# A change to a kernel

A Trainium2 kernel in raw Bass. Each change is traced through the code before it is run; then its result is given, and at the end why.

## The reference

~~~python
import numpy as np
import jax
import jax.numpy as jnp
def _softmax(x, axis=-1):
    return jax.nn.softmax(x, axis=axis)
def _gelu(x):
    return jax.nn.gelu(x, approximate=True)
def _silu(x):
    return jax.nn.silu(x)
def _sigmoid(x):
    return jax.nn.sigmoid(x)
def _layernorm(x, axis=-1, eps=1e-05):
    m = jnp.mean(x, axis=axis, keepdims=True)
    v = jnp.var(x, axis=axis, keepdims=True)
    return (x - m) / jnp.sqrt(v + eps)
def _scatter_add(tgt, idx, src, axis=0):
    return tgt.at[idx].add(src)
def _segment_sum(src, seg, n):
    return jax.ops.segment_sum(src, seg, n)
kernel_name = 'mk_adj_preln_d1_adj_r2_474416'
def setup_inputs(seed: int=0):
    np.random.seed(seed)
    _w = jnp.asarray
    def _rec_inputs():
        import jax
        import jax.numpy as jnp
        _gk = jax.random.key(seed)
        x = -9.806e-05 + 1 * jax.random.normal(jax.random.fold_in(_gk, 1), (4096, 64), jnp.float32)
        _a = jax.random.bernoulli(jax.random.fold_in(_gk, 2), 0.00390625, (4096, 4096))
        _af = _a.astype(jnp.float32)
        adj = _af
        return (x, adj)
    x, adj = _rec_inputs()
    def _L0_gnn_setup():
        import jax, jax.numpy as jnp
        import numpy as np
        N, D_IN, D_OUT = (4096, 64, 64)
        MAX_NEIGH = 100
        DECAY = 0.5
        key = jax.random.key(seed)
        k1, k2, k3, k4 = jax.random.split(key, 4)
        stdv = 1.0 / np.sqrt(D_OUT)
        inputs = {'input': jax.random.normal(k1, (N, D_IN), dtype=jnp.float32), 'adj': jax.random.randint(k2, (N, N), 0, 2).astype(jnp.float32), 'weight': jax.random.uniform(k3, (D_IN, D_OUT), minval=-stdv, maxval=stdv, dtype=jnp.float32), 'bias': jax.random.uniform(k4, (D_OUT,), minval=-stdv, maxval=stdv, dtype=jnp.float32)}
        return inputs
    _L0_gnn_all = _L0_gnn_setup()
    _L0_gnn_in = {k: v for k, v in _L0_gnn_all.items() if k in ('weight', 'bias')}
    del _L0_gnn_all
    return {'x': x, 'adj': adj, 'L0_gnn_weight': _L0_gnn_in['weight'], 'L0_gnn_bias': _L0_gnn_in['bias']}
def reference(x, adj, L0_gnn_weight, L0_gnn_bias):
    import jax
    import jax.numpy as jnp
    def _L0_gnn_ref(input, adj, weight, bias):
        import jax, jax.numpy as jnp
        import numpy as np
        N, D_IN, D_OUT = (4096, 64, 64)
        MAX_NEIGH = 100
        DECAY = 0.5
        support = input @ weight
        mask = (adj != 0).astype(support.dtype)
        rank = jnp.cumsum(mask, axis=1)
        deg = rank[:, -1:]
        k = jnp.minimum(deg, float(MAX_NEIGH))
        pos = rank - (deg - k)
        w = mask * jnp.where(pos > 0, DECAY ** (k - pos), 0.0)
        out = w @ support + bias
        return out
    h = jnp.maximum(_layernorm(x, axis=-1), 0.0)
    x = x + _L0_gnn_ref(h, adj, L0_gnn_weight, L0_gnn_bias)
    return x
_drawn_inputs = setup_inputs
def setup_inputs(seed=0):
    import zlib
    import numpy as np
    out = dict(_drawn_inputs(seed))
    spreads = {}
    factors = {}
    for name, (base, spread) in spreads.items():
        noise = np.random.default_rng([zlib.crc32(name.encode()), seed]).standard_normal(out[name].shape)
        drawn = base * np.exp(spread * noise) if base else spread * noise
        out[name] = jnp.asarray(drawn.astype(out[name].dtype))
    for name, factor in factors.items():
        out[name] = (out[name] * factor).astype(out[name].dtype)
    return out
~~~

## The kernel

This version passes the check below. Lines that stand in the diff are not repeated here, as marked.

~~~python
import concourse.bass as bass
from concourse import mybir
from contextlib import ExitStack
def gnn_decay_kernel(nc, x, adj, weight, bias, out):
    fp32 = mybir.dt.float32
    bf16 = mybir.dt.bfloat16
    fp8 = mybir.dt.float8e3
    i16 = mybir.dt.int16
    u16 = mybir.dt.uint16
    u8 = mybir.dt.uint8
    i8 = mybir.dt.int8
    ALU = mybir.AluOpType
    ACT = mybir.ActivationFunctionType
    AX = mybir.AxisListType
    N, D = x.shape
    P = 128
# ... lines 17 to 24 stand in the diff
    MAX_NEIGH = 100
    STEP = 128.0
    OWN = 128 * STEP
# ... lines 28 to 41 stand in the diff
    SHIFT = FIRST[SIZES.index(2)] % 2
    UNIT_OF = [u for u in range(NU) for _ in range(SIZES[u])]
    TAKEN = [STEPS[u] + (MARKS[u] < SIZES[u]) for u in range(NU)]
    def taken_until(u):
        return sum(TAKEN[v] for v in range(u % FLIGHT, u, FLIGHT))
    def batches_until(u):
        return sum(STEPS[v] // BATCH for v in range(u % FLIGHT, u, FLIGHT) if MARKS[v] < SIZES[v])
    def halved_until(u):
        return sum(2 if CHAINS[v] == 2 else 1 for v in range(u))
    SLOTS = max(STARTS[u] + LAGS[u] + STEPS[u] for u in range(NU))
    adj_t = adj.rearrange("(q n) j -> n q j", n=NT)
    out_t = out.rearrange("(q n) d -> q n d", n=NT)
    ctx = ExitStack()
    with ctx:
        def sb(name, shape, dt):
            return ctx.enter_context(nc.sbuf_tensor(name, shape, dt))
        def pb(name, shape, dt):
            return ctx.enter_context(nc.psum_tensor(name, shape, dt))
        def sem(name):
            return ctx.enter_context(nc.semaphore(name))
        adj_b = sb("adj_b", [P, LOADS, N], bf16)
        masks = sb("masks", [P, RING, N], u8)
        part1 = sb("part1", [P, 2 * P * 2 * 4], u16)
        part2 = sb("part2", [P, 2 * P * 2 * 2], u16)
        sums = sb("sums", [P, SUMS, 2, 2 * P + 1], u16)
        sums_4 = sb("sums_4", [P, 1, 4 * P + 1], u16)
        later = sb("later", [P, SUMS, 2, 2 * P + 1], bf16)
        later_4 = sb("later_4", [P, 1, 4 * P + 1], bf16)
        powers = sb("powers", [P, FLIGHT, max(STEPS) + 1, 4 * P], bf16)
        support = sb("support", [P, T, 3, D], bf16)
        bias_b = sb("bias_b", [P, D], fp32)
# ... lines 73 to 84 stand in the diff
        minus = sb("minus", [P, P], bf16)
        diag_own = sb("diag_own", [P, P], bf16)
        diag_past = sb("diag_past", [P, P], bf16)
        diag_step = sb("diag_step", [P, P], bf16)
# ... lines 89 to 96 stand in the diff
        adj_loaded = [sem(f"adj_loaded{k}") for k in range(LOADS)]
        zeroed = sem("zeroed")
        w2_zeroed = sem("w2_zeroed")
        consts_ready = sem("consts_ready")
        rests_ready = sem("rests_ready")
        sum_ready = sem("sum_ready")
        mean_ready = sem("mean_ready")
        cen_ready = [sem(f"cen_ready{f}") for f in range(2)]
        sq_ready = sem("sq_ready")
# ... lines 106 to 118 stand in the diff
        halved = sem("halved")
        sums_ready = sem("sums_ready")
        later_ready = sem("later_ready")
        chain_ready = [sem(f"chain_ready{c}") for c in range(FLIGHT)]
        powers_ready = [sem(f"powers_ready{c}") for c in range(FLIGHT)]
        floored = [sem(f"floored{c}") for c in range(FLIGHT)]
        weights_ready = [sem(f"weights_ready{c}") for c in range(FLIGHT)]
        acc_ready = [sem(f"acc_ready{a}") for a in range(ACCS)]
        low_added = [sem(f"low_added{a}") for a in range(ACCS)]
# ... lines 128 to 140 stand in the diff
            return of_4 if CHAINS[u] == 4 else of_2[:, u % SUMS, 0:SIZES[u], :]
        block = ctx.enter_context(nc.Block())
        @block.sync
        def _(sp):
            for f in range(2):
                sp.dma_start(half_of(x_sb, f), half_of(x.rearrange("(p t) d -> p t d", t=T), f))\
                  .then_inc(x_loaded[f], 16)
            for u in range(NU):
                sp.wait_ge(rows_done[u % ACCS], u // ACCS + 1)
                rows = slice(FIRST[u], FIRST[u] + SIZES[u])
                sp.dma_start(out_t[:, rows, :], x_sb[:, rows, :]).then_inc(stored, 16)
            sp.wait_ge(stored, 16 * NU)
# ... lines 153 to 179 stand in the diff
        def _(act):
            act.wait_ge(w2_zeroed, 2)
            act.dma_start(w2[0:D, 0:D], weight).then_inc(weight_loaded, 16)
            act.dma_start(w2[D:2 * D, D:2 * D], weight).then_inc(weight_loaded, 16)
# ... lines 184 to 205 stand in the diff
                    u = UNIT_OF[n - RING]
                    act.wait_ge(chain_ready[u % FLIGHT], taken_until(u) + TAKEN[u])
                at = slice(j * N // PIECES, (j + 1) * N // PIECES)
                nc.scalar.activation(masks[:, (n + SHIFT) % RING, at].bitcast(i8), adj_b[:, n % LOADS, at],
                                     ACT.Sign).then_inc(signs_ready, 1)
            def weigh(u, b):
                c = u % FLIGHT
# ... lines 213 to 249 stand in the diff
                            weigh(u, g - STARTS[u])
# ... lines 251 to 256 stand in the diff
                if n in SIGNED:
                    dve.wait_ge(signs_ready, PIECES * (1 + sum(m < n for m in SIGNED)))
                    two = masks[:, (n + SHIFT) % RING, :].bitcast(u16)
                    nc.vector.tensor_scalar(two, two, 0x0101, None, ALU.bitwise_and).then_inc(mask_ready, 1)
                    return
                dve.wait_ge(adj_loaded[n % LOADS], 16 * (n // LOADS + 1))
                if n >= RING:
                    u = UNIT_OF[n - RING]
                    dve.wait_ge(chain_ready[u % FLIGHT], taken_until(u) + TAKEN[u])
                nc.vector.tensor_scalar(masks[:, (n + SHIFT) % RING, :], adj_b[:, n % LOADS, :], 0.0, 1.0,
                                        ALU.not_equal, ALU.mult).then_inc(mask_ready, 1)
            def halve(u, ins, outs, length, done):
                at = ins.rearrange("q (c t) -> q c t", t=2 * length)
                return nc.vector.tensor_tensor(outs, at[:, :, 0:length],
                                               at[:, :, length:2 * length], ALU.add).then_inc(done, 1)
            def halve_1(u):
                n, k = FIRST[u], SIZES[u]
                at = (n + SHIFT) % RING
                dve.wait_ge(mask_ready, n + k)
                halve(u, masks[:, at:at + k, :].rearrange("q k n -> q (k n)").bitcast(u16),
                      part1[:, 0:k * N // 4].rearrange("q (c t) -> q c t", t=STEPS[u] // 4), STEPS[u] // 4, halved)
            def halve_2(u):
                if CHAINS[u] == 4:
                    return
                k = SIZES[u]
                dve.wait_ge(halved, halved_until(u) + 1)
                halve(u, part1[:, 0:k * N // 4], part2[:, 0:k * N // 8].rearrange("q (c t) -> q c t", t=STEPS[u] // 8),
                      STEPS[u] // 8, halved)
            def halve_3(u):
                k, h = SIZES[u], CHAINS[u]
                dve.wait_ge(halved, halved_until(u + 1))
                if u == 0:
                    dve.wait_ge(rests_ready, 2)
                if u >= SUMS:
                    dve.wait_ge(later_ready, FIRST[u - SUMS + 1])
                at = (part2[:, 0:k * N // 8] if h == 2 else part1[:, 0:k * N // 4])\
                    .rearrange("q (k c t) -> q k c t", k=k, t=2)
                nc.vector.tensor_tensor(runs_of(sums, sums_4, u)[:, :, 0:h * P], at[:, :, :, 0], at[:, :, :, 1],
                                        ALU.add).then_inc(sums_ready, 1)
            def scan(u, k):
                dve.wait_ge(sums_ready, u + 1)
                if k == 0 and u >= SUMS:
                    dve.wait_ge(chain_ready[(u - SUMS) % FLIGHT], taken_until(u - SUMS) + 1)
                two = runs_of(sums, sums_4, u)[:, k, :].bitcast(u8).rearrange("q (r e) -> q e r", e=2)
                nc.vector.tensor_tensor_scan(runs_of(later, later_4, u)[:, k, ::-1], two[:, 0, ::-1], two[:, 1, ::-1],
                                             (OWN + STEP) / STEP if k < MARKS[u] else 0.0,
                                             ALU.add, ALU.add).then_inc(later_ready, 1)
            def floor(u, j):
                c = u % FLIGHT
                first, last = BATCH * j + (1 if j else 0), BATCH * j + BATCH
                dve.wait_ge(powers_ready[c], taken_until(u) + last + 1)
                bits = powers[:, c, first:last + 1, plain(u)].bitcast(i16)
                nc.vector.tensor_scalar(bits, bits, STEP, None, ALU.max).then_inc(floored[c], 1)
            def differ(u, j):
                c = u % FLIGHT
                dve.wait_ge(floored[c], batches_until(u) + j + 1)
                before = powers[:, c, BATCH * j:BATCH * j + BATCH, plain(u)]
                after = powers[:, c, BATCH * j + 1:BATCH * j + BATCH + 1, plain(u)]
                nc.vector.tensor_tensor(before, before, after, ALU.subtract).then_inc(weights_ready[c], 1)
            def parts_of(u):
                return acc[u % ACCS][:, 0:SIZES[u] * 3 * D].rearrange("q (k s d) -> q k s d", s=3, d=D)
            def rows_of(u):
# ... lines 319 to 324 stand in the diff
                dve.wait_ge(low_added[u % ACCS], u // ACCS + 1)
                nc.vector.tensor_tensor(sum_b[:, u % ACCS, 0:SIZES[u], :], parts_of(u)[:, :, 1, :], sum_a[:, u % ACCS, 0:SIZES[u], :],
                                        ALU.add).then_inc(middle_added[u % ACCS], 1)
            def add_high(u):
                dve.wait_ge(middle_added[u % ACCS], u // ACCS + 1)
                nc.vector.tensor_tensor(rows_of(u), parts_of(u)[:, :, 0, :], sum_b[:, u % ACCS, 0:SIZES[u], :],
                                        ALU.add).then_inc(rows_done[u % ACCS], 1)
            def row_sums(f):
                dve.wait_ge(x_loaded[f], 16)
                nc.vector.reduce_sum(per_row(row_sum, f), half_of(x_sb, f), AX.X).then_inc(sum_ready, 1)
            def means(f):
                dve.wait_ge(sum_ready, f + 1)
                nc.vector.tensor_scalar(per_row(mean, f), per_row(row_sum, f), 1.0 / D, None,
                                        ALU.mult).then_inc(mean_ready, 1)
            def center(f):
# ... lines 340 to 351 stand in the diff
                nc.vector.reciprocal(rough[:, :], std[:, :]).then_inc(ln_step, 1)
                dve.wait_ge(ln_step, 2)
                nc.vector.tensor_tensor(newton_a[:, :], rough[:, :], rough[:, :], ALU.mult).then_inc(ln_step, 1)
                dve.wait_ge(ln_step, 3)
                nc.vector.tensor_tensor(newton_b[:, :], newton_a[:, :], var_eps[:, :], ALU.mult).then_inc(ln_step, 1)
                dve.wait_ge(ln_step, 4)
                nc.vector.tensor_scalar(newton_c[:, :], newton_b[:, :], -0.5 * SCALE, 1.5 * SCALE,
# ... lines 359 to 424 stand in the diff
                        add_low(u)
                    if g == done + 1:
                        add_middle(u)
                    if g == done + 2:
                        add_high(u)
                for u in range(NU):
                    if MARKS[u] < SIZES[u] and g - STARTS[u] in range(BATCH + 1, STEPS[u] + 2, BATCH):
                        differ(u, (g - STARTS[u] - 1) // BATCH - 1)
# ... lines 433 to 461 stand in the diff
                c, hs = u % FLIGHT, CHAINS[u]
# ... lines 463 to 468 stand in the diff
                        at = (k * hs + h) * P
                        last = nc.tensor.matmul(chain[c][:, at:at + P], behind[:, hs - 1 - h], diag_base[:, :],
                                                start=(k + h == 0), stop=False, skip_group_check=True)
                if MARKS[u] < SIZES[u]:
                    last.then_inc(chain_ready[c], 1)
            def count(u, s, k, h):
                c = u % FLIGHT
                t = T - 1 - STEPS[u] * h - s
                at = (k * CHAINS[u] + h) * P
                marked = k < MARKS[u]
                n = FIRST[u] + k
                if s and marked:
                    nc.tensor.matmul(chain[c][:, at:at + P], column(n, t + 1), diag_past[:, :],
                                     start=False, stop=False, skip_group_check=True)
                return nc.tensor.matmul(chain[c][:, at:at + P], column(n, t),
                                        diag_own[:, :] if marked else diag_step[:, :],
                                        start=False, stop=True, skip_group_check=True)
            def product(u, s, k, h):
                t = T - 1 - STEPS[u] * h - s
                at = (k * CHAINS[u] + h) * P
                return nc.tensor.matmul(acc[u % ACCS][:, k * 3 * D:(k + 1) * 3 * D],
                                        powers[:, u % FLIGHT, s + 1 if k < MARKS[u] else s, at:at + P],
                                        support[:, t, :, :].rearrange("p s d -> p (s d)"),
                                        start=(s == 0 and k == 0 and h == 0),
# ... lines 493 to 500 stand in the diff
                    pe.wait_ge(powers_ready[c], taken_until(u) + s + 1)
                elif s % BATCH == 0:
                    pe.wait_ge(weights_ready[c], batches_until(u) + s // BATCH + 1)
            def counted(u, s):
                c = u % FLIGHT
                if MARKS[u] < SIZES[u]:
                    pe.wait_ge(powers_ready[c], taken_until(u) + s + 1)
# ... lines 508 to 538 stand in the diff
                    if u is not None and g == STARTS[u]:
                        base(u)
                        u = None
                    for v in vs:
                        before_products(v, g - STARTS[v] - LAGS[v])
                    if u is not None:
                        counted(u, g - STARTS[u] - 1)
                    for i in range(4):
                        for v in vs:
                            if i < SIZES[v] * CHAINS[v]:
                                last = product(v, g - STARTS[v] - LAGS[v], i // CHAINS[v], i % CHAINS[v])
                                if i + 1 == SIZES[v] * CHAINS[v] and g - STARTS[v] - LAGS[v] == STEPS[v] - 1:
                                    last.then_inc(acc_ready[v % ACCS], 1)
                        if u is not None and i < SIZES[u] * CHAINS[u]:
# ... lines 553 to 558 stand in the diff
    import concourse.bacc as bacc
    from concourse import mybir as mb
    from concourse.bass_utils import run_bass_kernel_spmd
    nc = bacc.Bacc("TRN2", target_bir_lowering=False, num_devices=1)
    arrays, args = {}, []
    for name in _INS:
        a = np.ascontiguousarray(inputs[name])
        arrays[f"in_{name}"] = a
        args.append(nc.dram_tensor(f"in_{name}", a.shape, mb.dt.from_np(a.dtype), kind="ExternalInput").ap())
    shape = inputs["x"].shape
    args.append(nc.dram_tensor("out_0", shape, mb.dt.float32, kind="ExternalOutput").ap())
    gnn_decay_kernel(nc, *args)
    r = run_bass_kernel_spmd(nc, [arrays], core_ids=[0])
    return r.results[0]["out_0"]
~~~

## The check

Each version is built for the chip and then run in the instruction-level simulator with its race detector on. The run must end, and the outputs must be finite and agree with the reference within bounds. A version can fail by a data race, a semaphore race, a deadlock, NaN or inf, wrong values, a read of memory that it has not written, or a refusal by the build. The simulator fills memory that was never written with NaN and refuses most reads of bytes that still belong to an earlier tile. The race detector takes semaphore waits and drains, with what follows from them, as order. Queue order serves between TensorE's matmuls and transposes, except in the row-tile case below; on another engine it does not order a compute instruction's write after an earlier compute instruction's read, whatever the distance. It also counts as data races, when nothing orders them, two engines on one PSUM bank and 32-partition quadrant, reads included; two matmuls from different row tiles of one tiling mode into one bank and quadrant; and two Pool instructions in which different Q7 cores both read or both write the same 16 partitions, the cores being counted from each operand's start partition. A wait on an engine's compute instruction covers its earlier compute instructions. Most reads of SBUF or PSUM bytes last written under another tensor's name are refused, padding included.

## Change 1, to the kernel above

~~~diff
--- before.py
+++ after.py
@@ -17,8 +17,8 @@
     T = N // P
     NT = N // P
     FLIGHT = 3
-    BATCH = 8
-    LOADS = 6
+    BATCH = 4
+    LOADS = 8
     RING = 12
     SUMS = 3
     ACCS = 4
@@ -28,14 +28,13 @@
     UNIT = 2.0 ** -6
     SCALE = 2.0 ** (127 - MAX_NEIGH)
     EPS = 1e-5
-    Q = T // 4
     SIZES = [1, 1, 1, 2, 2, 2, 2, 2, 2, 2, 2, 2, 2, 2, 2, 2, 2, 1]
     CHAINS = [4, 2, 2, 2, 2, 2, 2, 2, 2, 2, 2, 2, 2, 2, 2, 2, 2, 4]
     STEPS = [T // h for h in CHAINS]
-    MARKS = [1, 1, 1, 2, 1, 2, 1, 1, 2, 1, 1, 2, 1, 1, 0, 0, 1, 1]
-    STARTS = [0, 5, 10, 15, 22, 28, 33, 39, 45, 50, 56, 62, 67, 73, 79, 84, 90, 96]
-    LAGS = [14, 10, 8, 11, 11, 11, 11, 11, 11, 11, 11, 11, 11, 11, 11, 11, 11, 8]
-    SIGNED = {20: 46}
+    MARKS = [1, 1, 1, 2, 2, 1, 2, 2, 0, 2, 2, 0, 2, 2, 0, 0, 0, 0]
+    STARTS = [0, 5, 7, 13, 23, 29, 34, 40, 46, 51, 57, 63, 68, 74, 80, 85, 91, 97]
+    LAGS = [7, 6, 8, 11, 11, 11, 11, 11, 11, 11, 11, 11, 11, 11, 11, 11, 11, 8]
+    SIGNED = {}
     PIECES = 8
     NU = len(SIZES)
     FIRST = [sum(SIZES[:u]) for u in range(NU)]
@@ -73,12 +72,15 @@
         sum_a = sb("sum_a", [P, ACCS, 2, D], fp32)
         sum_b = sb("sum_b", [P, ACCS, 2, D], fp32)
         x_sb = sb("x_sb", [P, T, D], fp32)
-        cen = sb("cen", [P, T, D], fp32)
-        h_t = sb("h_t", [P, T // 2, P], fp32)
-        sq = adj_b[:, LOADS - 1, :].bitcast(fp32).rearrange("p (t d) -> p t d", d=D)
-        row_sum, mean, sq_sum, var_eps, std, rough, newton_a, newton_b, newton_c, rstd = (
-            sb(n, [P, T], fp32) for n in ("row_sum", "mean", "sq_sum", "var_eps", "std", "rough", "newton_a",
+        own_room = powers[:, 2, :, :].rearrange("p s c -> p (s c)")
+        cen = own_room[:, 0:2 * T * D].bitcast(fp32).rearrange("p (t d) -> p t d", d=D)
+        h_t = own_room[:, 2 * T * D:4 * T * D].bitcast(fp32).rearrange("p (a b) -> p a b", b=P)
+        sq_t = powers[:, 1, :, :].rearrange("p s c -> p (s c)")[:, 0:2 * T * D].bitcast(fp32)\
+            .rearrange("p (a b) -> p a b", b=P)
+        row_sum, mean, var_eps, std, rough, newton_a, newton_b, newton_c, rstd = (
+            sb(n, [P, T], fp32) for n in ("row_sum", "mean", "var_eps", "std", "rough", "newton_a",
                                           "newton_b", "newton_c", "rstd"))
+        pair_sum = sb("pair_sum", [P, 2], fp32)
         warm = sb("warm", [P, 1], fp32)
         w2 = sb("w2", [P, P], fp32)
         ident_f = sb("ident_f", [P, P], fp32)
@@ -89,8 +91,10 @@
         diag_base = sb("diag_base", [P, P], bf16)
         chain = [pb(f"chain{c}", [P, 512], fp32) for c in range(FLIGHT)]
         acc = [pb(f"acc{a}", [P, 512], fp32) for a in range(ACCS)]
-        turned = (acc[0], acc[1])
-        split = (acc[2], acc[3])
+        spare = pb("spare", [P, 512], fp32)
+        turned = (spare, chain[2])
+        split = acc
+        sq_sum = chain[1]
         x_loaded = [sem(f"x_loaded{f}") for f in range(2)]
         bias_loaded = sem("bias_loaded")
         weight_loaded = sem("weight_loaded")
@@ -106,13 +110,12 @@
         sq_sum_ready = sem("sq_sum_ready")
         ln_step = sem("ln_step")
         std_ready = sem("std_ready")
-        unit_rows = sem("unit_rows")
         h_turned = sem("h_turned")
         h_t_ready = sem("h_t_ready")
-        split_ready = sem("split_ready")
-        high_ready = sem("high_ready")
-        middle_ready = sem("middle_ready")
-        low_ready = sem("low_ready")
+        support_ready = sem("support_ready")
+        scaled = [sem(f"scaled{i}") for i in range(4)]
+        part_taken = [sem(f"part_taken{i}") for i in range(4)]
+        part_ready = [sem(f"part_ready{i}") for i in range(4)]
         xb_ready = sem("xb_ready")
         signs_ready = sem("signs_ready")
         mask_ready = sem("mask_ready")
@@ -128,13 +131,17 @@
         middle_added = [sem(f"middle_added{a}") for a in range(ACCS)]
         rows_done = [sem(f"rows_done{a}") for a in range(ACCS)]
         stored = sem("stored")
-        BLOCKS = (3, 1, 2, 0)
+        RUNS = T // 8
+        def pairs_of(tensor, i):
+            return tensor.rearrange("p (r i two) d -> p r i (two d)", i=4, two=2)[:, :, 3 - i, :]
+        def steps_of(tensor, i):
+            return tensor.rearrange("p (r i two) d -> p r i two d", i=4, two=2)[:, :, 3 - i, :, :]
         def half_of(tensor, f):
-            return tensor[:, :, :].rearrange("p (h e t) d -> p e h t d", h=2, e=2)[:, 1 - f]
+            return tensor[:, :, :].rearrange("p (r e t) d -> p e r t d", r=RUNS, e=2)[:, 1 - f]
         def per_row(tensor, f):
-            return tensor[:, :].rearrange("p (h e t) -> p e h t", h=2, e=2)[:, 1 - f]
+            return tensor[:, :].rearrange("p (r e t) -> p e r t", r=RUNS, e=2)[:, 1 - f]
         def spread(tensor, f):
-            return per_row(tensor, f).unsqueeze(3).to_broadcast([P, 2, Q, D])
+            return per_row(tensor, f).unsqueeze(3).to_broadcast([P, RUNS, T // RUNS // 2, D])
         def plain(u):
             return slice(MARKS[u] * CHAINS[u] * P, SIZES[u] * CHAINS[u] * P)
         def runs_of(of_2, of_4, u):
@@ -153,27 +160,29 @@
         @block.gpsimd
         def _(pool):
             def load(n):
-                if n == LOADS - 1:
-                    pool.wait_ge(sq_sum_ready, 2)
                 if n >= LOADS:
                     pool.wait_ge(mask_ready, n - LOADS + 1)
                 pool.dma_start(adj_b[:, n % LOADS, :], adj_t[n]).then_inc(adj_loaded[n % LOADS], 16)
             nc.gpsimd.memset(warm[:, :], 1.0).then_inc(w2_zeroed, 1)
             nc.gpsimd.memset(w2[:, :], 0.0).then_inc(w2_zeroed, 1)
+            load(0)
             for m in (ident_f, minus, diag_own, diag_past, diag_step, diag_base):
                 nc.gpsimd.memset(m[:, :], 0.0).then_inc(zeroed, 1)
-            pool.wait_ge(zeroed, 6)
+            nc.gpsimd.memset(pair_sum[:, :], 1.0).then_inc(zeroed, 1)
+            pool.wait_ge(zeroed, 7)
             for m, value in ((ident_f, 1.0), (diag_base, -STEP), (diag_own, OWN / UNIT),
                              (diag_past, -(OWN + STEP) / UNIT), (diag_step, -STEP / UNIT), (minus, -1.0)):
                 nc.gpsimd.affine_select(out=m[:, :], in_=m[:, :], compare_op=ALU.not_equal, fill=value, base=0,
                                         pattern=[[-1, P]], channel_multiplier=1).then_inc(consts_ready, 1)
-            for n in range(4):
+            nc.gpsimd.affine_select(out=pair_sum[:, :], in_=pair_sum[:, :], compare_op=ALU.is_ge, fill=0.0, base=0,
+                                    pattern=[[-D, 2]], channel_multiplier=1).then_inc(zeroed, 1)
+            pool.wait_ge(zeroed, 8)
+            nc.gpsimd.affine_select(out=pair_sum[:, :], in_=pair_sum[:, :], compare_op=ALU.is_ge, fill=0.0, base=D - 1,
+                                    pattern=[[D, 2]], channel_multiplier=-1).then_inc(consts_ready, 1)
+            for n in range(1, 4):
                 load(n)
             nc.gpsimd.memset(sums[:, :, :, :], 0.0).then_inc(rests_ready, 1)
             nc.gpsimd.memset(sums_4[:, :, :], 0.0).then_inc(rests_ready, 1)
-            pool.wait_ge(mean_ready, 2)
-            nc.gpsimd.tensor_tensor(half_of(cen, 1), half_of(x_sb, 1), spread(mean, 1),
-                                    ALU.subtract).then_inc(cen_ready[1], 1)
             for n in range(4, NT):
                 load(n)
         @block.scalar
@@ -184,22 +193,25 @@
             act.dma_start(bias_b[:, :], bias.rearrange("(a d) -> a d", a=1).to_broadcast([P, D]))\
                .then_inc(bias_loaded, 16)
             nc.scalar.activation(warm[:, :], warm[:, :], ACT.Sqrt)
-            def square(f):
-                act.wait_ge(cen_ready[f], 1)
-                nc.scalar.activation(half_of(sq, f), half_of(cen, f), ACT.Square).then_inc(sq_ready, 1)
+            def square(i):
+                act.wait_ge(h_turned, i + 1)
+                nc.scalar.activation(sq_t[:, 4 * i:4 * i + 4, :], turned[i % 2][:, :].rearrange("p (a b) -> p a b", a=4),
+                                     ACT.Square).then_inc(sq_ready, 1)
             def root():
                 act.wait_ge(ln_step, 1)
                 nc.scalar.activation(std[:, :], var_eps[:, :], ACT.Sqrt).then_inc(std_ready, 1)
             def turn_h(i):
                 act.wait_ge(h_turned, i + 1)
-                t = 4 * BLOCKS[i]
-                nc.scalar.activation(h_t[:, t:t + 4, :], turned[i % 2][:, :].rearrange("p (a b) -> p a b", a=4),
+                nc.scalar.activation(h_t[:, 4 * i:4 * i + 4, :], turned[i % 2][:, :].rearrange("p (a b) -> p a b", a=4),
                                      ACT.Relu).then_inc(h_t_ready, 1)
-            def part(i, s, ready):
-                act.wait_ge(split_ready, 6 * (i // 2) + 2 * s + i % 2 + 1)
-                t = 8 * BLOCKS[i]
-                nc.scalar.activation(support[:, t:t + 8, s, :], split[i % 2][:, :].rearrange("p (t d) -> p t d", d=D),
-                                     ACT.Copy).then_inc(ready, 1)
+            def part(i, s):
+                if s:
+                    act.wait_ge(part_taken[i], s)
+                else:
+                    act.wait_ge(scaled[i], 1)
+                nc.scalar.activation(steps_of(support[:, :, s, :], i),
+                                     split[i][:, :].rearrange("p (r two d) -> p r two d", two=2, d=D),
+                                     ACT.Copy).then_inc(part_ready[i], 1)
             def signs(n, j):
                 act.wait_ge(adj_loaded[n % LOADS], 16 * (n // LOADS + 1))
                 if n >= RING:
@@ -213,37 +225,21 @@
                 if b == 0 and MARKS[u] == SIZES[u]:
                     return
                 act.wait_ge(chain_ready[c], taken_until(u) + b + 1 - (MARKS[u] == SIZES[u]))
+                if u in (1, 2) and b <= 1:
+                    act.wait_ge(sq_sum_ready if u == 1 else support_ready, 4)
                 cols = slice(0, SIZES[u] * CHAINS[u] * P) if b else plain(u)
                 nc.scalar.activation(powers[:, c, b, cols].bitcast(i16), chain[c][:, cols], ACT.Relu,
                                      bias=(MAX_NEIGH + 1) * STEP).then_inc(powers_ready[c], 1)
             square(0)
+            turn_h(0)
             square(1)
+            turn_h(1)
+            square(2)
+            turn_h(2)
+            square(3)
+            turn_h(3)
             root()
             for g in range(SLOTS):
-                if g == 5:
-                    turn_h(0)
-                    turn_h(1)
-                if g == 6:
-                    part(0, 0, high_ready)
-                    part(1, 0, high_ready)
-                if g == 7:
-                    part(0, 1, middle_ready)
-                    part(1, 1, middle_ready)
-                if g == 8:
-                    part(0, 2, low_ready)
-                    part(1, 2, low_ready)
-                if g == 8:
-                    turn_h(2)
-                    turn_h(3)
-                if g == 9:
-                    part(2, 0, high_ready)
-                    part(3, 0, high_ready)
-                if g == 10:
-                    part(2, 1, middle_ready)
-                    part(3, 1, middle_ready)
-                if g == 11:
-                    part(2, 2, low_ready)
-                    part(3, 2, low_ready)
                 for c in range(FLIGHT):
                     for u in range(c, NU, FLIGHT):
                         if 0 <= g - STARTS[u] <= STEPS[u]:
@@ -251,6 +247,24 @@
                 for n in SIGNED:
                     if 0 <= g - SIGNED[n] < PIECES:
                         signs(n, g - SIGNED[n])
+                if g == 1:
+                    part(0, 0)
+                    part(1, 0)
+                if g == 2:
+                    part(2, 0)
+                    part(3, 0)
+                if g == 3:
+                    part(0, 1)
+                    part(1, 1)
+                if g == 4:
+                    part(2, 1)
+                    part(3, 1)
+                if g == 5:
+                    part(0, 2)
+                    part(1, 2)
+                if g == 6:
+                    part(2, 2)
+                    part(3, 2)
         @block.vector
         def _(dve):
             def mask(n):
@@ -319,6 +333,7 @@
                 return x_sb[:, FIRST[u]:FIRST[u] + SIZES[u], :]
             def add_low(u):
                 dve.wait_ge(acc_ready[u % ACCS], u // ACCS + 1)
+                dve.wait_ge(xb_ready, 4 * (FIRST[u] + SIZES[u] - 1) // T + 1)
                 nc.vector.tensor_tensor(sum_a[:, u % ACCS, 0:SIZES[u], :], parts_of(u)[:, :, 2, :], rows_of(u),
                                         ALU.add).then_inc(low_added[u % ACCS], 1)
             def add_middle(u):
@@ -340,12 +355,9 @@
                 dve.wait_ge(mean_ready, f + 1)
                 nc.vector.tensor_tensor(half_of(cen, f), half_of(x_sb, f), spread(mean, f),
                                         ALU.subtract).then_inc(cen_ready[f], 1)
-            def square_sums(f):
-                dve.wait_ge(sq_ready, f + 1)
-                nc.vector.reduce_sum(per_row(sq_sum, f), half_of(sq, f), AX.X).then_inc(sq_sum_ready, 1)
             def variance():
-                dve.wait_ge(sq_sum_ready, 2)
-                nc.vector.tensor_scalar(var_eps[:, :], sq_sum[:, :], 1.0 / D, EPS, ALU.mult,
+                dve.wait_ge(sq_sum_ready, 4)
+                nc.vector.tensor_scalar(var_eps[:, :], sq_sum[:, 0:T], 1.0 / D, EPS, ALU.mult,
                                         ALU.add).then_inc(ln_step, 1)
             def deviation():
                 dve.wait_ge(std_ready, 1)
@@ -359,66 +371,74 @@
                                         ALU.mult, ALU.add).then_inc(ln_step, 1)
                 dve.wait_ge(ln_step, 5)
                 nc.vector.tensor_tensor(rstd[:, :], newton_c[:, :], rough[:, :], ALU.mult).then_inc(ln_step, 1)
-            def normalize(f):
+            def scale(i):
                 dve.wait_ge(ln_step, 6)
-                dve.wait_ge(cen_ready[f], 1)
-                nc.vector.tensor_tensor(half_of(cen, f), half_of(cen, f), spread(rstd, f),
-                                        ALU.mult).then_inc(unit_rows, 1)
+                dve.wait_ge(support_ready, i + 1)
+                of_block = rstd[:, :].rearrange("p (r i two) -> p r i two", i=4, two=2)[:, :, 3 - i, :]
+                block_of = split[i][:, :].rearrange("p (r two d) -> p r two d", two=2, d=D)
+                nc.vector.tensor_tensor(block_of, block_of, of_block.unsqueeze(3).to_broadcast([P, RUNS, 2, D]),
+                                        ALU.mult).then_inc(scaled[i], 1)
             def add_bias(f):
                 dve.wait_ge(bias_loaded, 16)
-                dve.wait_ge(cen_ready[f], 1)
-                nc.vector.tensor_tensor(half_of(x_sb, f), half_of(x_sb, f),
-                                        bias_b[:, :].unsqueeze(1).unsqueeze(1).to_broadcast([P, 2, Q, D]),
+                rows = slice(f * T // 4, (f + 1) * T // 4)
+                nc.vector.tensor_tensor(x_sb[:, rows, :], x_sb[:, rows, :],
+                                        bias_b[:, :].unsqueeze(1).to_broadcast([P, T // 4, D]),
                                         ALU.add).then_inc(xb_ready, 1)
             row_sums(0)
+            means(0)
             row_sums(1)
-            means(0)
+            center(0)
             means(1)
-            center(0)
-            square_sums(0)
+            center(1)
             mask(0)
             halve_1(0)
-            square_sums(1)
             halve_2(0)
             halve_3(0)
             scan(0, 0)
+            mask(1)
             variance()
-            mask(1)
             halve_1(1)
             deviation()
+            scale(0)
             halve_2(1)
+            scale(1)
             halve_3(1)
             scan(1, 0)
-            normalize(0)
+            scale(2)
+            scale(3)
             mask(2)
             halve_1(2)
-            normalize(1)
             halve_2(2)
             halve_3(2)
             scan(2, 0)
             mask(3)
-            add_bias(0)
-            add_bias(1)
-            dve.wait_ge(xb_ready, 2)
             for g in range(SLOTS + 4):
                 for u in range(NU):
                     if MARKS[u] < SIZES[u] and g - STARTS[u] in range(BATCH + 1, STEPS[u] + 2, BATCH):
                         floor(u, (g - STARTS[u] - 1) // BATCH - 1)
+                if g == 15:
+                    add_bias(0)
+                if g == 24:
+                    add_bias(1)
+                if g == 50:
+                    add_bias(2)
+                if g == 72:
+                    add_bias(3)
                 for u in range(NU):
                     to = STARTS[u] - g
                     if u >= 3 and to == 9 and FIRST[u] > 3:
                         mask(FIRST[u])
                     if u >= 3 and to == 7 and SIZES[u] > 1:
                         mask(FIRST[u] + 1)
+                    if u >= 3 and to == 7:
+                        halve_1(u)
                     if u >= 3 and to == 6:
-                        halve_1(u)
-                    if u >= 3 and to == 5:
                         halve_2(u)
                     if u >= 3 and to == 4:
                         halve_3(u)
-                    if u >= 3 and to == 3:
+                    if u >= 3 and to == 4:
                         scan(u, 0)
-                    if u >= 3 and to == 2 and SIZES[u] > 1:
+                    if u >= 3 and to == 3 and SIZES[u] > 1:
                         scan(u, 1)
                     done = STARTS[u] + LAGS[u] + STEPS[u]
                     if g == done:
@@ -433,29 +453,33 @@
         @block.tensor
         def _(pe):
             def turn_h(i):
-                pe.wait_ge(unit_rows, i // 2 + 1)
+                pe.wait_ge(cen_ready[i // 2], 1)
                 if i >= 2:
                     pe.wait_ge(h_t_ready, i - 1)
+                    pe.wait_ge(sq_ready, i - 1)
                 for q in range(4):
-                    t = 8 * BLOCKS[i] + 2 * q
                     last = nc.tensor.transpose(turned[i % 2][:, q * P:(q + 1) * P],
-                                               cen[:, t:t + 2, :].rearrange("p t d -> p (t d)"), ident_f[:, :])
+                                               pairs_of(cen[:, :, :], i)[:, q, :], ident_f[:, :])
                 last.then_inc(h_turned, 1)
+            def sum_squares(i):
+                pe.wait_ge(sq_ready, i + 1)
+                for q in range(4):
+                    t = 8 * q + 6 - 2 * i
+                    last = nc.tensor.matmul(sq_sum[:, t:t + 2], sq_t[:, 4 * i + q, :], pair_sum[:, :],
+                                            start=(q == 0), stop=True, skip_group_check=True)
+                last.then_inc(sq_sum_ready, 1)
             def make_support(i):
                 pe.wait_ge(weight_loaded, 32)
                 pe.wait_ge(h_t_ready, i + 1)
-                if i >= 2:
-                    pe.wait_ge(low_ready, i - 1)
                 for q in range(4):
-                    last = nc.tensor.matmul(split[i % 2][:, q * P:(q + 1) * P], h_t[:, 4 * BLOCKS[i] + q, :],
+                    last = nc.tensor.matmul(split[i][:, q * P:(q + 1) * P], h_t[:, 4 * i + q, :],
                                             w2[:, :], start=(q == 0), stop=True, skip_group_check=True)
-                last.then_inc(split_ready, 1)
-            def take_off(i, s, ready):
-                pe.wait_ge(ready, i + 1)
-                t = 8 * BLOCKS[i]
-                nc.tensor.matmul(split[i % 2][:, :].rearrange("p (t d) -> p t d", d=D), minus[:, :],
-                                 support[:, t:t + 8, s, :], start=False, stop=True,
-                                 skip_group_check=True).then_inc(split_ready, 1)
+                last.then_inc(support_ready, 1)
+            def take_off(i, s):
+                pe.wait_ge(part_ready[i], s + 1)
+                nc.tensor.matmul(split[i][:, :].rearrange("p (r two d) -> p r two d", two=2, d=D), minus[:, :],
+                                 steps_of(support[:, :, s, :], i), start=False, stop=True,
+                                 skip_group_check=True).then_inc(part_taken[i], 1)
             def column(n, t):
                 return masks[:, (n + SHIFT) % RING, :].bitcast(fp8).rearrange("q (p t) -> q p t", t=T)[:, :, t]
             def base(u):
@@ -463,6 +487,8 @@
                 pe.wait_ge(later_ready, FIRST[u] + SIZES[u])
                 if u >= FLIGHT:
                     pe.wait_ge(powers_ready[c], taken_until(u))
+                if u == 1:
+                    pe.wait_ge(ln_step, 1)
                 for k in range(SIZES[u]):
                     behind = runs_of(later, later_4, u)[:, k, 1:].rearrange("q (p r) -> q r p", r=hs)
                     for h in range(hs):
@@ -493,8 +519,10 @@
                                         stop=(s == STEPS[u] - 1 and h == CHAINS[u] - 1), skip_group_check=True)
             def before_products(u, s):
                 c = u % FLIGHT
-                if u == 0 and s == 0:
-                    pe.wait_ge(low_ready, 4)
+                if u < ACCS and s < 8:
+                    pe.wait_ge(part_ready[s // 2], 3)
+                    if s == 0:
+                        pe.wait_ge(part_ready[u], 3)
                 if s == 0 and u >= ACCS:
                     pe.wait_ge(rows_done[u % ACCS], u // ACCS)
                 if MARKS[u] == SIZES[u]:
@@ -508,31 +536,16 @@
                 elif s:
                     pe.wait_ge(powers_ready[c], taken_until(u) + s)
             pe.wait_ge(consts_ready, 6)
+            turn_h(0)
+            turn_h(1)
+            pe.wait_ge(consts_ready, 7)
+            sum_squares(0)
+            turn_h(2)
+            sum_squares(1)
+            turn_h(3)
+            sum_squares(2)
+            sum_squares(3)
             for g in range(SLOTS):
-                if g == 5:
-                    turn_h(0)
-                    turn_h(1)
-                if g == 6:
-                    make_support(0)
-                    make_support(1)
-                if g == 7:
-                    take_off(0, 0, high_ready)
-                    take_off(1, 0, high_ready)
-                if g == 8:
-                    take_off(0, 1, middle_ready)
-                    take_off(1, 1, middle_ready)
-                if g == 8:
-                    turn_h(2)
-                    turn_h(3)
-                if g == 9:
-                    make_support(2)
-                    make_support(3)
-                if g == 10:
-                    take_off(2, 0, high_ready)
-                    take_off(3, 0, high_ready)
-                if g == 11:
-                    take_off(2, 1, middle_ready)
-                    take_off(3, 1, middle_ready)
                 for c in range(FLIGHT):
                     u = max((v for v in range(c, NU, FLIGHT) if STARTS[v] <= g <= STARTS[v] + STEPS[v]), default=None)
                     vs = [v for v in range(c, NU, FLIGHT) if 0 <= g - STARTS[v] - LAGS[v] < STEPS[v]]
@@ -553,6 +566,23 @@
                             last = count(u, g - STARTS[u] - 1, i // CHAINS[u], i % CHAINS[u])
                             if i + 1 == SIZES[u] * CHAINS[u]:
                                 last.then_inc(chain_ready[c], 1)
+                if g == 1:
+                    make_support(0)
+                    make_support(1)
+                    make_support(2)
+                    make_support(3)
+                if g == 2:
+                    take_off(0, 0)
+                    take_off(1, 0)
+                if g == 3:
+                    take_off(2, 0)
+                    take_off(3, 0)
+                if g == 4:
+                    take_off(0, 1)
+                    take_off(1, 1)
+                if g == 5:
+                    take_off(2, 1)
+                    take_off(3, 1)
 _INS = ["x", "adj", "L0_gnn_weight", "L0_gnn_bias"]
 def kernel(**inputs):
     import numpy as np
~~~

### Trace

1. Diff, in order.
 - Constants: `BATCH` 8→4, `LOADS` 6→8, new `MARKS`, `STARTS`, `LAGS`, and an empty `SIGNED`.
 - Buffers: `cen` and `h_t` become views of `powers[:, 2]`, `sq_t` a view of `powers[:, 1]`; `pair_sum` is new.
 - PSUM: `spare` is new, `turned = (spare, chain[2])`, `split = acc`, `sq_sum = chain[1]`.
 - Semaphores: `support_ready`, `scaled`, `part_taken`, `part_ready` replace five.
 - Views: `half_of`, `pairs_of`, `steps_of`.
 - Pool: early `load(0)`, two `affine_select` for `pair_sum`; its centering is dropped.
 - Scalar: square/turn prologue, `part` by slot, extra wait in `weigh`.
 - Vector: `scale` in PSUM, four `add_bias`, `xb_ready` wait, halving and scans shifted.
 - Tensor: `sum_squares`, `make_support`, `take_off`, waits in `base` and `before_products`.

2. Space. `adj_b` grows by 2×8 KiB; `cen` and `h_t` release 8 KiB each. The rest shrinks slightly. PSUM: 3 chain + 4 acc + 1 spare = 8 banks, which fits exactly.
 Each `powers` slot holds 17×512 = 8704 bf16. `cen` uses 0–4095 and `h_t` 4096–8191; `sq_t` uses 4096. All fit, under the name `powers`.

3. Index maps. `pairs_of(.., i)` yields t = 8r+6−2i+two. For i=0,1 that is 4..7 of each eight, which is `half_of(.., 0)` (e=1), matching `cen_ready[i // 2]`. `sum_squares` writes `t = 8 * q + 6 - 2 * i` and the next column, covering all 32.
 `pair_sum` keeps 1 where p−64c≥0 and 63−p+64c≥0, so each column sums one row's 64 squares.
 `start=(q == 0)` clears the bits of chain[1]'s bank but no data; the Trainium skill (PSUM) says only bits are cleared, so earlier columns survive and each later write overwrites. Closed.

4. Are `turned` banks rewritten while ScalarE reads? `turn_h(2)` waits `h_t_ready` 1 and `sq_ready` 1, `turn_h(3)` waits 2 and 2. ScalarE's order is square, turn, square, turn, so both readers are covered. `base(2)` in chain[2] follows `make_support(3)`, which waited `h_t_ready` 4; that wait covers the squares too.

5. Is chain[1] written while VectorE reads `sq_sum`? `base(1)` has `pe.wait_ge(ln_step, 1)`, and variance produces that first increment.

6. Do `weigh` writes hit live `sq_t` or `h_t`? Units 1 and 2 are fully marked, so b=0 returns and b=1 waits `sq_sum_ready` 4 or `support_ready` 4. TensorE's reads of `sq_t`, and of `cen` and `h_t`, are then complete. Later rows and units follow that wait on ScalarE. Each product reads only rows and columns its own unit wrote. No stale fp32 reaches an output.

7. Support arithmetic: relu(cen)·rstd equals relu(cen·rstd), as rstd is positive. `scale` multiplies `[P,4,2,64]` from PSUM by an SBUF broadcast, one PSUM tensor input, fp32 out. It has the same dimension count as `spread` in the passing version.
 `take_off` has no start: `make_support` set every column's bit in the bank, and VectorE writes do not alter bits, so it adds to the scaled value as intended.
 Bank order: `support_ready` → `scaled[i]` → `part_ready` 1 → `part_taken` 1 → `part_ready` 2 → and so on. Each access to acc[i] waits for the previous one.

8. Can those slots deadlock? TensorE g=0 needs scan(0,0), issued before variance. Its g=1 count s=0 needs no powers, then it makes support; `scale(0)` waits for that. ScalarE g=1 weighs b=1, then parts 0 and 1. TensorE g=2 needs both. Parts (0,1) at g=3 use `take_off` of g=2; (2,2) at g=6 uses g=5. Products begin at g=7. `base(1)` at g=5 needs scan(1,0), behind scale(0) and scale(1), both fed from g=1. No cycle.

9. Do products wait for the right support? t mod 8 = 7−s mod 8, so i = s//2 for s<8, as waited. `part_ready[u] >= 3` at s=0 also frees acc[u] for units 0..3. Later reuse waits `rows_done`: unit 0 adds high at g=17, unit 4 starts products at 34; unit 13 at 103, unit 17 at 105. Sound.

10. New schedule on chain and powers. Three units apart: 0+8≤13, 5+16≤23, 23+16≤40, 80+16≤97, so counting runs never overlap on a chain.
 Powers reuse needs the new start after the old start+lag: 13>7, 40>34, 97>91. `weigh` waits on a count issued after those products.

11. Batches of 4. Sixteen steps give floors at offsets 5, 9, 13, 17; the last waits 17 values, equal to `TAKEN` of an unmarked or mixed unit. `differ(j+1)` overwrites row 4j+4 that `differ(j)` read; its `floored` wait is on an instruction issued after `differ(j)`. Products at offset 11+4j follow `differ` at 5+4j. Unit 17 has 8 steps: offsets 5 and 9, with lag 8. Good.

12. VectorE write-after-read on scratch. `halve_1(u+1)` waits for a mask issued at S'−7 or S'−9, after `halve_2(u)` at S−6 (gaps of 5 or more from unit 3). For unit 17, mask(31) at 88 follows `halve_3(16)` at 87. `halve_2(u+1)` waits on `halve_1(u+1)` at S'−7, after `halve_3(u)` at S−4. In the prologue, mask(1) follows `halve_3(0)` and mask(2) follows `scan(1,0)`.
 Mask numbers stay ascending (4 at g=6, 5 at 14, 6 at 16), as the counted `mask_ready` requires. Ring reuse: mask 31 at 88 needs unit 11's counts, ended at 79.

13. `add_bias` lost its `cen_ready` wait. Could it overwrite `x_sb` that `center` still reads? Earlier VectorE waits, such as `sq_sum_ready` 4 through TensorE's `cen_ready`, already cover both centers. `add_low(0)` at g=15 is after `add_bias(0)` in the same slot. Unit 5 (rows 7, 8) needs 2 at g=56, supplied at 24; unit 13 (rows 23, 24) needs 4 at 101, supplied at 72. `xb_ready` threshold is (4·last)//32+1, correct.

14. Pool: `zeroed` reaches 7, then 8 through the first `pair_sum` select, before the second reads. `load(n)` for n≥8 waits for its slot's mask, and the dropped `sq_sum_ready` wait guarded an alias that no longer exists.

15. Weighing: no printed access lacks order, and no count is unreachable. The riskiest new access is ScalarE writing `powers[:, 2]` over `h_t`; `act.wait_ge(sq_sum_ready if u == 1 else support_ready, 4)` closes it. Some neighbouring lines are left out, so a little risk remains. The forecast is a pass.

Verdict before the run: it passes the check (chance of passing: 86 in 100).

### Result

The version passed the check. It also gave the right result on a Trainium2 chip.

## Why change 1 passed

A near version failed with a data race:

~~~text
RaceCondition: Serialization hazard (Pool instruction with Q7 core 0 writing SBUF partitions 64-79 then Pool instruction with Q7 core 4 writing SBUF partitions 64-79): the earlier instruction is Pool instruction #10 and engine Pool is only synchronized with Pool instructions through #8 when the current instruction issues; two Q7 cores both reading, or both writing, the same 16 SBUF partitions at the same time can corrupt data and hang the Pool engine (seen on trn2 hardware). Make the Pool engine wait for the earlier instruction's completion before it issues the current one.
Earlier instruction:
[cut]
~~~

From that version to this one (the hunks that bear on the fault; 6 others are left out):

~~~diff
--- before.py
+++ after.py
@@ -167,15 +167,17 @@
             nc.gpsimd.memset(w2[:, :], 0.0).then_inc(w2_zeroed, 1)
             load(0)
-            nc.gpsimd.memset(pair_sum[:, :], 0.0).then_inc(rests_ready, 1)
-            pool.wait_ge(rests_ready, 1)
-            nc.gpsimd.memset(pair_sum[0:D, 0:1], 1.0).then_inc(rests_ready, 1)
-            nc.gpsimd.memset(pair_sum[D:2 * D, 1:2], 1.0).then_inc(rests_ready, 1)
             for m in (ident_f, minus, diag_own, diag_past, diag_step, diag_base):
                 nc.gpsimd.memset(m[:, :], 0.0).then_inc(zeroed, 1)
-            pool.wait_ge(zeroed, 6)
+            nc.gpsimd.memset(pair_sum[:, :], 1.0).then_inc(zeroed, 1)
+            pool.wait_ge(zeroed, 7)
             for m, value in ((ident_f, 1.0), (diag_base, -STEP), (diag_own, OWN / UNIT),
                              (diag_past, -(OWN + STEP) / UNIT), (diag_step, -STEP / UNIT), (minus, -1.0)):
                 nc.gpsimd.affine_select(out=m[:, :], in_=m[:, :], compare_op=ALU.not_equal, fill=value, base=0,
                                         pattern=[[-1, P]], channel_multiplier=1).then_inc(consts_ready, 1)
+            nc.gpsimd.affine_select(out=pair_sum[:, :], in_=pair_sum[:, :], compare_op=ALU.is_ge, fill=0.0, base=0,
+                                    pattern=[[-D, 2]], channel_multiplier=1).then_inc(zeroed, 1)
+            pool.wait_ge(zeroed, 8)
+            nc.gpsimd.affine_select(out=pair_sum[:, :], in_=pair_sum[:, :], compare_op=ALU.is_ge, fill=0.0, base=D - 1,
+                                    pattern=[[D, 2]], channel_multiplier=-1).then_inc(consts_ready, 1)
             for n in range(1, 4):
                 load(n)
~~~

The place where this could most easily have broken is the Pool construction of `pair_sum`. In the near version, `nc.gpsimd.memset(pair_sum[D:2 * D, 1:2], 1.0)` starts at partition 64. The message counts Q7 cores from the operand's start, so core 0 writes partitions 64-79 there. The next full-height memset, which starts at 0, gives partitions 64-79 to core 4.

The message says exactly "Q7 core 0 writing SBUF partitions 64-79 then ... core 4". The part shown does not quote the pair's code, but the start-64 memset is the only printed Pool instruction that puts core 0 on partitions 64-79, and the first start-0 memset after it is the first of the `for m in (ident_f, ...)` loop. The message's "only synchronized ... through #8" fits `pool.wait_ge(rests_ready, 1)`, which covers the first `pair_sum` memset and the Pool instructions before it, but neither of the two partial memsets: the start-64 one is the second instruction after it, #10 to its #8.

This version writes `pair_sum[:, :]` whole: a memset to 1.0, then two `affine_select` instructions that cut it with `pattern=[[-D, 2]]` and `pattern=[[D, 2]]`. Every printed Pool compute operand now starts at partition 0, so core k always has partitions 16k to 16k+15 and no two cores meet on one block. `pool.wait_ge(zeroed, 7)` and `pool.wait_ge(zeroed, 8)` order the chained writes. The rule comes from the message and the check's statement of it; the GPSIMD page gives the start-0 map. The chip run of this version gave the right result.

The trace in hindsight. The forecast was right. Step 14 came nearest to the deciding place: it followed `zeroed` to 7 and then 8, but it checked only order between the `pair_sum` writes and did not test which Q7 core serves which partitions, the point on which the near version failed. Steps 4 to 6 closed the other aliasing risks (`sq_t`, `h_t`, `sq_sum`) with the right lines.

The result settles the residual doubt in step 15 about unseen lines, for this version in the simulator and on the chip.

To carry over. When a change builds a constant on Pool by writing part of its partitions, compare each operand's start partition with its neighbours' and look for a semaphore wait between instructions whose Q7 cores would share a block of 16 partitions.
